# A change to a kernel

A Trainium2 kernel in raw Bass. Each change is traced through the code before it is run; then its result is given, and at the end why.

## The inputs

From the reference program:

~~~python
kernel_name = 'mk_decoder_postln_d1_seqx_r4_95dfd9'
~~~

The reference program's inputs, by name, type and shape:

~~~text
x: float32 [16, 256, 512]
ctx_2048: float32 [16, 256, 512]
L0_attn_Wq: float32 [512, 512]
L0_attn_Wk: float32 [512, 512]
L0_attn_Wv: float32 [512, 512]
L0_attn_Wo: float32 [512, 512]
L0_attn_bo: float32 [512]
L0_attn_lq1: float32 [16]
L0_attn_lq2: float32 [16]
L0_attn_lk1: float32 [16]
L0_attn_lk2: float32 [16]
L0_xattn_decay: float32 [1, 16, 1]
L0_ffn_W_fc: float32 [2048, 512]
L0_ffn_W_proj: float32 [512, 2048]
~~~

## The kernel

This version passes the check below. Parts that the changes do not touch are left out, as marked.

~~~python
from contextlib import ExitStack
import concourse.bass as bass
from concourse import mybir
import numpy as np
F32 = mybir.dt.float32
F32R = mybir.dt.float32r
BF16 = mybir.dt.bfloat16
I32 = mybir.dt.int32
ALU = mybir.AluOpType
ACT = mybir.ActivationFunctionType
AX = mybir.AxisListType.X
P = 128
B, S, D = 16, 256, 512
T = B * S
SB = 512
NSB = T // SB
TT = SB // P
KC = D // P
H = 16
HD = D // H
QD = HD // 2
LANES = P // H
G = SB // LANES
HID = 2048
HC = HID // P
WGROUP = 64
FMAX = float(np.finfo(np.float32).max)
# ... lines 28 to 30 left out
QSCALE = float(QD) ** -0.5
SCAN_SCALE = 2.0 ** -20
SCAN_CLAMP = 2.0 ** 59
SCAN_VAR_MAX = FMAX / D * SCAN_SCALE ** 2
RSQRT_MAGIC = 1597463007.0
# ... lines 36 to 41 stand in the diff
    if m >= 2:
        return [ap]
# ... lines 44 to 48 left out
def program(nc, x_in, ctx_in, wq, wk, wv, wo, bo, lq1, lq2, lk1, lk2, decay, w_fc, w_proj, out):
    x_t = x_in.rearrange("b s d -> (b s) d").rearrange("(i t p) d -> i p t d", i=NSB, p=P)
    ctx_t = ctx_in.rearrange("b s d -> (b s) d").rearrange("(i t p) d -> i p t d", i=NSB, p=P)
# ... lines 52 to 61 stand in the diff
    w2_scr = nc.dram_tensor("w2_scr", [P, HC, D], F32, kind="Internal").ap()
    with ExitStack() as stack:
# ... lines 64 to 71 stand in the diff
                spot[r] = region[r]
        def sb(r, name, shape, dt):
            size = int(np.prod(shape[1:])) * (2 if dt == BF16 else 4)
            where = spot[r]
            spot[r] += (size + 31) // 32 * 32
            return nc.alloc_sbuf_tensor_at(name, shape, dt, offset=where)
# ... lines 78 to 87 left out
        o_ms = sb("s", "o_ms", [P, G], F32)
        o_rs = sb("s", "o_rs", [P, G], F32)
        nt1 = sb("s", "nt1", [P, G], F32)
        nt2 = sb("s", "nt2", [P, G], F32)
        gsum = sb("s", "gsum", [P, 2 * D // WGROUP], F32)
# ... lines 93 to 102 left out
        wh = sb("x", "wh", [P, 3, KC, D], F32R)
        wl = sb("x", "wl", [P, 3, KC, D], F32R)
        xth = sb("x", "xth", [P, KC, SB], F32R)
        xtl = sb("x", "xtl", [P, KC, SB], F32R)
        xa = sb("x", "xa", [P, TT, D], F32)
        f_sb = sb("x", "f_sb", [P, 3, SB], F32)
# ... lines 109 to 124 stand in the diff
        w_raw = sb("y", "w_raw", [P, 4, KC, D], F32)
        wo_st = sb("z", "wo_st", [P, 2, KC, D], F32R)
        restart()
        woh = sb("x", "woh", [P, KC, D], F32R)
        wol = sb("x", "wol", [P, KC, D], F32R)
# ... lines 130 to 149 left out
        ps_f = stack.enter_context(nc.psum_tensor("ps_f", [P, 2, 512], F32))
        ps_s = stack.enter_context(nc.psum_tensor("ps_s", [P, 4, 512], F32))
        ps_o = stack.enter_context(nc.psum_tensor("ps_o", [P, 512], F32))
        ps_t = stack.enter_context(nc.psum_tensor("ps_t", [P, 512], F32))
# ... lines 154 to 158 left out
        zeroed = sem("zeroed")
# ... lines 160 to 163 left out
        f_ps, f_ev = sem("f_ps"), sem("f_ev")
# ... lines 165 to 173 stand in the diff
        av_cp, av_sq = sem("av_cp"), sem("av_sq")
# ... lines 175 to 184 stand in the diff
        wo_ld, bo_ld, dec_ld, w1_ld = (sem(n) for n in ("wo_ld", "bo_ld", "dec_ld", "w1_ld"))
# ... lines 186 to 212 left out
        O_STEPS = 2 + RSQRT_STEPS
# ... lines 214 to 218 left out
        def rsqrt(step, y, x, t1, t2):
            step(nc.vector.tensor_scalar(y.bitcast(I32), x.bitcast(I32), -0.5, RSQRT_MAGIC, ALU.mult, ALU.add))
            for _ in range(3):
# ... lines 222 to 236 stand in the diff
            if isinstance(i, int) and i == 1:
                return ps_f[:, t % 2, :]
            return ps_o[:] if later(i) else (ps_f[:, 0, :], ps_f[:, 1, :], ps_o[:])[t % 3]
        def x2_bank(i, t):
            return ps_t[:] if t % 2 == 0 else ps_o[:] if later(i) else ps_f[:, 1, :]
# ... lines 242 to 257 left out
        def _(sp):
# ... lines 259 to 268 left out
            for part in range(2):
                sp.wait_ge(wtr_hi, 16)
                sp.wait_ge(wtr_lo, 16)
                sp.dma_start(wo_scr[part], wo_st[:, part, :, :].bitcast(F32)).then_inc(wo_wr, 16)
            def hold(*waits):
                for n, (signal, value) in enumerate(waits):
                    if n and not isinstance(value, int):
                        sp.sem_inc(passed, 1)
                    sp.wait_ge(signal, value)
            def f_written(i, chunks):
# ... lines 279 to 309 stand in the diff
            def w2_write(i):
                for r in range(2):
                    hold((wt_ev, at(i, 4, r + 3)))
                    sp.dma_start(w2_scr[:, bass.ds(i * 2 + r, 1), :],
                                 w_st[:, r:r + 1, :]).then_inc(wt_wr[r], 16)
            def body(i, do_2, do_1, do_o, last=False):
                if do_2:
                    v2_load(i - 2)
                if not later(i):
                    sp.dma_start(w_in[:].rearrange("p (r d) -> p r d", d=D), fc_t[i]).then_inc(wt_ld, 16)
                if not last:
                    hold((xt_ps, at(i, 4, 4)))
                    sp.dma_start(xa[:], x_t[i + 1]).then_inc(xa_ld, 16)
                if do_1:
                    first_half_load(i - 1)
                if later(i):
                    hold((wt_ps, at(i, 4, 0)))
                    sp.dma_start(w_in[:].rearrange("p (r d) -> p r d", d=D), fc_t[i]).then_inc(wt_ld, 16)
                    w2_write(i - 1)
# ... lines 329 to 335 stand in the diff
                hold((wt_ps, at(i, 4, 2)))
                sp.dma_start(w_in[:].rearrange("p (b n) -> p b n", b=4), proj_t[i]).then_inc(wt_ld, 16)
                for r in range(2):
                    hold((wt_ev, at(i, 4, r + 1)))
                    sp.dma_start(w1_scr[:, :, bass.ds(i * 256 + r * P, P)],
# ... lines 341 to 350 left out
            def load_first(i):
                sp.dma_start(cx[:], ctx_t[i]).then_inc(cx_ld, 16)
# ... lines 353 to 355 left out
            sp.dma_start(woh[:].bitcast(F32), wo_scr[0]).then_inc(wo_ld, 16)
            sp.dma_start(wol[:].bitcast(F32), wo_scr[1]).then_inc(wo_ld, 16)
            w2_write(NSB - 1)
            hold(*f_written(NSB - 1, (9, 10, 11)), *((w, at(NSB, 32, 0)) for w in wt_wr))
            sp.dma_start(bob[:], bo.rearrange("(a n) -> a n", a=1).to_broadcast([P, D])).then_inc(bo_ld, 16)
            sp.dma_start(xb[:], x_t[0]).then_inc(xb_ld, 16)
# ... lines 362 to 383 stand in the diff
            def body_b(i, prep, fin):
                if fin:
                    hold((o2_done, at(i, TT, 0)))
                    sp.dma_start(out_t[i - 1], res[:]).then_inc(out_wr, 16)
                if prep:
# ... lines 389 to 391 left out
                    sp.dma_start(xb[:], x_t[i + 2]).then_inc(xb_ld, 16)
# ... lines 393 to 402 left out
        def _(pe):
            pe.wait_ge(id_set, 2)
            for n in range(16):
# ... lines 406 to 410 left out
                for c in range(KC):
                    last = nc.tensor.transpose(ps_s[:, n % 4, c * P:(c + 1) * P],
# ... lines 413 to 416 left out
            def x_transpose(i, t):
# ... lines 418 to 427 left out
                for k in range(KC):
                    last = nc.tensor.transpose(x_bank(t)[:, k * P:(k + 1) * P], xa[:, t, k * P:(k + 1) * P], ident[:])
                last.then_inc(xt_ps, 1)
            def project(i, n, beside):
# ... lines 432 to 437 left out
                for k in range(KC):
                    for w, xx in ((wh, xth), (wh, xtl), (wl, xth)):
                        last = nc.tensor.matmul(ps_f[:, n % 2, :], w[:, n // 4, k, cols], xx[:, k, :],
                                                start=(k == 0 and xx is xth and w is wh),
                                                stop=(k == KC - 1 and w is wl))
                    if k == KC - 1:
                        last.then_inc(f_ps, 1)
                    beside(k)
            def scores(i, c, first, end):
                if first == 0:
                    if c % 2 == 0:
                        pe.wait_ge(qbd_ld, at(i, 256, 128 * (c // 2 + 1)))
                    if c == 0:
                        pe.wait_ge(k2_ld, at(i, 16, 16))
                    if c >= 2 or later(i):
                        pe.wait_ge(s_y, at(i, 4, c - 1))
# ... lines 454 to 472 stand in the diff
                            pe.wait_ge(s_y, at(NSB, 4, -1))
                        elif not (isinstance(i, int) and i == NSB - 2):
# ... lines 475 to 488 stand in the diff
                    tiles = TT if u == 0 or isinstance(i, int) and i == NSB - 1 else 2 * TT - 1
                    pe.wait_ge(xt_hi, at(i, TT, tiles))
                    pe.wait_ge(xt_lo, at(i, TT, tiles))
                pe.wait_ge(wt_qs, at(i, 2, u + 1))
                for k in range(4):
# ... lines 494 to 497 left out
                    last = nc.tensor.transpose(ps_t[:, k * P:(k + 1) * P], src, ident[:])
                last.then_inc(wt_ps, 1)
            def woven_scores(i, half, first, end):
                for c in range(2):
                    a, b = max(first - 32 * c, 0), min(end - 32 * c, 32)
                    if a < b:
                        scores(i, 2 * half + c, a, b)
            def woven_mix(i, first, end):
                mix(i, first // 16, first % 16, (end - 1) % 16 + 1)
            def body(i, do_2, do_1, do_o):
                for t in range(TT):
                    x_transpose(i, t)
                    if do_2:
                        woven_scores(i - 2, 1, CUTS_2[t], CUTS_2[t + 1])
                if later(i):
                    w_transpose(i - 1, 1, 0)
                if do_2:
# ... lines 515 to 532 left out
            def ctx_transpose(i, t):
# ... lines 534 to 541 left out
                for k in range(KC):
                    last = nc.tensor.transpose(ps_t[:, k * P:(k + 1) * P], cx[:, t, k * P:(k + 1) * P], ident[:])
                last.then_inc(cx_ps, 1)
            def out_project(i, t, beside=None):
                if t == 0:
                    pe.wait_ge(ot_hi, i + 1)
# ... lines 548 to 559 stand in the diff
                    pe.wait_ge(xx_lo, TT)
# ... lines 561 to 564 left out
                rows = slice(t * P, (t + 1) * P)
                for k in range(KC):
                    for a, w in ((oth, woh), (oth, wol), (otl, woh)):
                        last = nc.tensor.matmul(proj_bank(i, t), a[:, k, rows], w[:, k, :],
# ... lines 569 to 574 left out
            def scan_transpose(i, t):
# ... lines 576 to 580 left out
                for k in range(KC):
                    last = nc.tensor.transpose(ps_t[:, k * P:(k + 1) * P], kv[:, k, t * P:(t + 1) * P], ident[:])
                last.then_inc(rs_ps, 1)
            def x2_transpose(i, t):
                bank = x2_bank(i, t)
# ... lines 586 to 635 left out
            def mean_square(i):
# ... lines 637 to 641 left out
                for t in range(TT):
                    last = nc.tensor.matmul(ps_t[:, t:t + 1], h_acc[:, t * P:(t + 1) * P], ones[:],
# ... lines 644 to 663 left out
            mix(NSB - 2, 2, 0, G // 4)
            x2_transpose(0, 0)
            x2_transpose(0, 1)
            scores(NSB - 1, 3, 0, G // 2)
# ... lines 668 to 674 stand in the diff
                out_project(1, t, lambda k: woven_mix(NSB - 1, 32 * (t - 2) + 8 * k, 32 * (t - 2) + 8 * (k + 1)))
# ... lines 676 to 699 left out
        def _(act):
            for n in range(16):
                act.wait_ge(wtr_ps, n + 1)
                m, k = n // 4, n % 4
                for high, raw in zip(weight_columns(m, weight_part(m, k, wh, 0), True),
                                     weight_columns(m, ps_s[:, k, :], False)):
                    last = nc.scalar.activation(high, raw, ACT.Copy, scale=QSCALE if m == 0 else 1.0)
                last.then_inc(wtr_hi, 1)
            act.wait_ge(lam_step, 2)
            nc.scalar.activation(lexp[:], lsum[:], ACT.Exp).then_inc(lam_exp, 1)
            def x_upper(i, t):
# ... lines 711 to 713 left out
                nc.scalar.activation(xth[:, :, t * P:(t + 1) * P], x_bank(t).rearrange("p (k t) -> p k t", k=KC),
                                     ACT.Copy).then_inc(xt_hi, 1)
            def f_copy(i, n):
# ... lines 717 to 746 stand in the diff
                    act.wait_ge(wt_wr[r], at(i, 32, 16 * u))
                nc.scalar.activation(w_st[:, r, :], ps_t[:], ACT.Copy).then_inc(wt_ev, 1)
            def body(i, do_2, do_1, do_o):
                for t in range(TT):
                    x_upper(i, t)
                if later(i):
# ... lines 753 to 761 stand in the diff
                    if n in W_FIRST:
# ... lines 763 to 770 left out
                        exps(i - 1, 1)
# ... lines 772 to 781 stand in the diff
                    act.wait_ge(op_ps, at(i, TT, 0))
                nc.scalar.activation(oth[:], ot[:], ACT.Copy).then_inc(ot_hi, 1)
            def ctx_square(i, t):
# ... lines 785 to 787 left out
                nc.scalar.activation(kv[:, :, t * P:(t + 1) * P], ps_t[:].rearrange("p (k t) -> p k t", k=KC),
                                     ACT.Square).then_inc(cx_sq, 1)
# ... lines 790 to 861 left out
        def _(v):
            for n in range(16):
# ... lines 864 to 866 left out
                for low, high, raw in zip(weight_columns(m, weight_part(m, k, wl, 1), True),
                                          weight_columns(m, weight_part(m, k, wh, 0), True),
                                          weight_columns(m, ps_s[:, k, :], False)):
                    last = nc.vector.scalar_tensor_tensor(out=low, in0=raw, scalar=QSCALE if m == 0 else 1.0,
# ... lines 871 to 876 left out
            nc.vector.tensor_reduce(out=lsum[:], in_=lprod[:], op=ALU.add, axis=AX).then_inc(lam_step, 1)
            v.wait_ge(lam_exp, 1)
            nc.vector.tensor_tensor(lam[:], lexp[:, 0:1], lexp[:, 1:2], ALU.subtract).then_inc(lam_step, 1)
            v.wait_ge(lam_step, 3)
            nc.vector.tensor_scalar(lam[:], lam[:], LAM_INIT, None, ALU.add).then_inc(lam_step, 1)
            v.wait_ge(lam_step, 4)
            def x_lower(i, t):
                v.wait_ge(xt_ps, at(i, TT, t + 1))
                v.wait_ge(xt_hi, at(i, TT, t + 1))
                cols = slice(t * P, (t + 1) * P)
                nc.vector.tensor_tensor(xtl[:, :, cols], x_bank(t).rearrange("p (k t) -> p k t", k=KC),
                                        xth[:, :, cols].bitcast(F32), ALU.subtract).then_inc(xt_lo, 1)
# ... lines 889 to 901 stand in the diff
                v.wait_ge(s_cap, at(i, 4, c + 1))
                nc.vector.scalar_tensor_tensor(out=y, in0=y, scalar=FMAX,
                                               in1=mx.unsqueeze(2).to_broadcast([P, G // 2, 2 * H]),
                                               op0=ALU.min, op1=ALU.subtract).then_inc(s_sub, 1)
            def soft_second(i, c):
                s, gh = c // 2, c % 2
                groups = slice(gh * (G // 2), (gh + 1) * (G // 2))
                inv = row_inv[:, c % 2, :]
                v.wait_ge(s_exp, at(i, 4, c + 1))
                nc.vector.tensor_reduce(out=row_sum[:, c % 2, :], in_=sc[:, c % 2, :, :], op=ALU.add,
                                        axis=AX).then_inc(s_sum, 1)
# ... lines 913 to 937 stand in the diff
                def step(ins):
                    n[0] += 1
# ... lines 940 to 958 stand in the diff
                if u == 1:
# ... lines 960 to 993 stand in the diff
                v.wait_ge(ot_hi, i + 1)
                if later(i):
                    v.wait_ge(op_ps, at(i, TT, 0))
                nc.vector.tensor_tensor(otl[:], ot[:], oth[:].bitcast(F32), ALU.subtract).then_inc(ot_lo, 1)
            def add_projection(i, t):
                v.wait_ge(op_ps, at(i, TT, t + 1))
                v.wait_ge(xb_bias, at(i, TT, t + 1))
                nc.vector.tensor_tensor(xb[:, t, :], proj_bank(i, t), xb[:, t, :], ALU.add).then_inc(y_done, 1)
                v.wait_ge(y_done, at(i, TT, t + 1))
                nc.vector.bn_stats(stats[:, t, :], xb[:, t, :]).then_inc(y_st, 1)
            def norm(i, sem_, per, first, ready, src, dst, done, eps=LN_EPS, scale=None, var_max=None, parts=stats):
                n = [first]
                def step(ins):
                    n[0] += 1
                    ins.then_inc(sem_, 1)
                    v.wait_ge(sem_, at(i, per, n[0]))
# ... lines 1010 to 1061 left out
            def hidden_rms(i):
                n = [0]
                def step(ins):
                    n[0] += 1
                    ins.then_inc(m_step, 1)
                    v.wait_ge(m_step, at(i, M_STEPS, n[0]))
# ... lines 1068 to 1071 left out
            def add_hidden(i, t):
# ... lines 1073 to 1075 left out
                nc.vector.scalar_tensor_tensor(out=res[:, t, :], in0=res[:, t, :], scalar=h_rs[:, t:t + 1],
                                               in1=x2c[:, t, :], op0=ALU.mult, op1=ALU.add).then_inc(o1_done, 1)
                v.wait_ge(o1_done, at(i, TT, t + 1))
                nc.vector.bn_stats(o_stats[:, t, :], res[:, t, :]).then_inc(o1_st, 1)
            def out_norm(i):
                norm(i, m2_step, N_STEPS_LN, 0, o1_st, res, res, o2_done, parts=o_stats)
# ... lines 1082 to 1087 stand in the diff
            add_projection(0, 0)
            soft_second(NSB - 2, 2)
# ... lines 1090 to 1095 stand in the diff
            for c in (0, 1):
# ... lines 1097 to 1122 stand in the diff
            def body_b(i, prep, fin):
                for j in range(HC):
# ... lines 1125 to 1156 left out
        def _(pool):
            nc.gpsimd.memset(ident[:], 0.0).then_inc(id_set, 1)
            pool.wait_ge(id_set, 1)
            nc.gpsimd.affine_select(out=ident[:], in_=ident[:], compare_op=ALU.not_equal, fill=1.0, base=0,
                                    pattern=[[-1, P]], channel_multiplier=1).then_inc(id_set, 1)
            nc.gpsimd.memset(ones[:], 1.0).then_inc(const_ok, 1)
            pool.wait_ge(wtr_ps, 16)
# ... lines 1164 to 1188 stand in the diff
                        add_bias(i + 1, j)
                    pool.wait_ge(h_done, at(i, HC, j + 1))
                    src = h_sb[:, j % 4, :]
                    if j == 0:
                        if fin:
                            pool.wait_ge(ms_ps, i)
                        nc.gpsimd.tensor_tensor(h_acc[:], src, src, ALU.mult).then_inc(hq_done, 1)
# ... lines 1196 to 1218 left out
~~~

## The check

Each version is built for the chip and then run in the instruction-level simulator with its race detector on. The run must end, and the outputs must be finite and agree with the reference within bounds. A version can fail by a data race, a semaphore race, a deadlock, NaN or inf, wrong values, a read of memory that it has not written, or a refusal by the build. The simulator fills memory that was never written with NaN and refuses most reads of bytes that still belong to an earlier tile. The race detector takes semaphore waits and drains, with what follows from them, as order. Queue order serves between TensorE's matmuls and transposes, except in the row-tile case below; on another engine it does not order a compute instruction's write after an earlier compute instruction's read, whatever the distance. It also counts as data races, when nothing orders them, two engines on one PSUM bank and 32-partition quadrant, reads included; two matmuls from different row tiles of one tiling mode into one bank and quadrant; and two Pool instructions in which different Q7 cores both read or both write the same 16 partitions, the cores being counted from each operand's start partition. A wait on an engine's compute instruction covers its earlier compute instructions. Most reads of SBUF or PSUM bytes last written under another tensor's name are refused, padding included.

## Change 1, to the kernel above

~~~diff
--- before.py
+++ after.py
@@ -36,6 +36,8 @@
 RSQRT_STEPS = 10
 def at(i, per, k):
     return i * per + k
+def lane_slot(t):
+    return (t % 4) * 2 + t // 4
 def later(i):
     return not (isinstance(i, int) and i == 0)
 def weight_columns(m, ap, stored):
@@ -52,10 +54,9 @@
     out_t = out.rearrange("b s d -> (b s) d").rearrange("(i t p) d -> i p t d", i=NSB, p=P)
     fc_t = w_fc.rearrange("(i r p) d -> i p r d", i=NSB, p=P)
     proj_t = w_proj.rearrange("(b p) (i n) -> i p b n", p=P, i=NSB)
-    q_scr = nc.dram_tensor("q_scr", [NSB, LANES, D, G], F32, kind="Internal").ap()
+    q_scr = nc.dram_tensor("q_scr", [NSB, D, SB], F32, kind="Internal").ap()
     k_scr = nc.dram_tensor("k_scr", [NSB, LANES, D, G], F32, kind="Internal").ap()
     v_scr = nc.dram_tensor("v_scr", [NSB, LANES, D, G], F32, kind="Internal").ap()
-    d_scr = nc.dram_tensor("d_scr", [P, H * G], F32, kind="Internal").ap()
     o_scr = nc.dram_tensor("o_scr", [NSB, LANES, D, G], F32, kind="Internal").ap()
     wo_scr = nc.dram_tensor("wo_scr", [2, P, KC, D], F32, kind="Internal").ap()
     w1_scr = nc.dram_tensor("w1_scr", [P, KC, HID], F32, kind="Internal").ap()
@@ -64,8 +65,8 @@
         def sem(name):
             return stack.enter_context(nc.semaphore(name))
         base = (nc.sbuf_base + 31) // 32 * 32
-        region = {"x": base, "y": base + 92 * 1024, "z": base + 124 * 1024,
-                  "c": base + 156 * 1024, "s": base + 202 * 1024}
+        region = {"x": base, "y": base + 90 * 1024, "z": base + 122 * 1024,
+                  "c": base + 154 * 1024, "s": base + 202 * 1024}
         spot = dict(region)
         def restart():
             for r in "xyzc":
@@ -109,16 +110,15 @@
         w_in = sb("x", "w_in", [P, 2 * D], F32)
         w_b = sb("x", "w_b", [P, 2 * D], BF16)
         w_pos = sb("x", "w_pos", [P, 2 * D], BF16)
-        w_neg = sb("x", "w_neg", [P, 2 * D], BF16)
         w_st = sb("x", "w_st", [P, 2, D], F32)
         qbd = sb("y", "qbd", [P, LANES, H, G], F32)
         dbd = sb("z", "dbd", [P, LANES, H, G], F32)
         k2 = sb("c", "k2", [P, 2 * H, G], F32)
         v2 = sb("c", "v2", [P, HD, G], F32)
         sc = sb("c", "sc", [P, 2, G // 2, 2 * H], F32)
-        p1 = sb("c", "p1", [P, H, G], F32)
-        p2 = sb("c", "p2", [P, H, G // 2], F32)
-        diff = sb("c", "diff", [P, H, G], F32)
+        st = sb("c", "st", [P, G // 2, 2 * H], F32)
+        p1 = sb("c", "p1", [P, G, H], F32)
+        dt = sb("c", "dt", [P, H, G], F32)
         o_sb = sb("c", "o_sb", [P, HD, G], F32)
         o_sq = sb("c", "o_sq", [P, 2, SB], F32)
         restart()
@@ -165,9 +165,9 @@
         f_wr = [sem(f"f_wr{n}") for n in range(3)]
         qbd_ld = sem("qbd_ld")
         k2_ld, v2_ld, dbd_ld = sem("k2_ld"), sem("v2_ld"), sem("dbd_ld")
-        d_wr, o_wr = sem("d_wr"), sem("o_wr")
+        d_tr, o_wr = sem("d_tr"), sem("o_wr")
         s_ps = sem("s_ps")
-        s_neg, s_y, s_max, s_cap = sem("s_neg"), sem("s_y"), sem("s_max"), sem("s_cap")
+        s_neg, s_y, s_add, s_max, s_cap = (sem(n) for n in ("s_neg", "s_y", "s_add", "s_max", "s_cap"))
         s_sub, s_exp, s_sum = sem("s_sub"), sem("s_exp"), sem("s_sum")
         s_inv, s_lam, s_p2, s_diff = sem("s_inv"), sem("s_lam"), sem("s_p2"), sem("s_diff")
         av_ps = sem("av_ps")
@@ -175,10 +175,12 @@
         o_red = sem("o_red")
         o_step = sem("o_step")
         o_done = sem("o_done")
+        o_rdy = sem("o_rdy")
         wt_ld = sem("wt_ld")
         wt_b = sem("wt_b")
         wt_step = sem("wt_step")
         wt_pn = sem("wt_pn")
+        wt_sg = sem("wt_sg")
         wt_q, wt_qs = sem("wt_q"), sem("wt_qs")
         wt_ps, wt_ev = sem("wt_ps"), sem("wt_ev")
         wt_wr = [sem(f"wt_wr{n}") for n in range(2)]
@@ -222,15 +224,17 @@
                 step(nc.vector.tensor_tensor(t1, y, y, ALU.mult))
                 step(nc.vector.scalar_tensor_tensor(out=t2, in0=t1, scalar=-0.5, in1=x, op0=ALU.mult, op1=ALU.mult))
                 step(nc.vector.scalar_tensor_tensor(out=y, in0=t2, scalar=1.5, in1=y, op0=ALU.add, op1=ALU.mult))
-        CUTS_2 = [0, 5, 10, 15, 18, 22, 27, 32, 38, 43, 48, 54, 59, 64]
-        CUTS_1 = [0, 0, 0, 7, 13, 20, 26, 33, 39, 46, 52, 58, 64]
-        CUTS_M = [0, 6, 12, 16, 22, 28, 32, 38, 44, 48, 54, 60, 64]
+        CUTS_2 = [0, 0, 32, 32, 32, 32, 32, 32, 32, 32, 32, 32, 32, 64]
+        CUTS_1 = [0, 0, 0, 0, 32, 32, 32, 32, 32, 32, 32, 32, 64]
+        CUTS_M = [0, 0, 0, 0, 16, 16, 32, 32, 32, 32, 48, 48, 64]
         W_FIRST = (7, 8)
         W_SECOND = 1
         def mix_bank(i, c):
             if c % 2 == 0:
                 return ps_f[:, 0, :] if isinstance(i, int) and i == NSB - 2 else ps_s[:, 0, :]
             return ps_o[:]
+        def o_chunk(c):
+            return o_sb[:].rearrange("p e (j g) -> p e j g", j=4)[:, :, :, 4 * c:4 * (c + 1)]
         def x_bank(t):
             return ps_t[:] if t % 2 == 0 else ps_f[:, 0, :]
         def proj_bank(i, t):
@@ -279,31 +283,30 @@
                 return [(f_wr[n % 3], at(i, 64, 16 * (n // 3 + 1))) for n in chunks]
             def q_load(i, s):
                 for t in range(LANES):
-                    sp.dma_start(qbd[H * t:H * (t + 1), t, :, :],
-                                 q_scr[i, t, s * 256:(s + 1) * 256, :].rearrange("(d a) g -> d a g", a=H)
-                                 ).then_inc(qbd_ld, 16)
+                    sp.dma_start(qbd[H * t:H * (t + 1), lane_slot(t), :, :],
+                                 q_scr[i, s * 256:(s + 1) * 256, t * G:(t + 1) * G]
+                                 .rearrange("(d a) g -> d a g", a=H)).then_inc(qbd_ld, 16)
             def k2_load(i):
                 sp.dma_start(k2[:], k_scr[i].rearrange("t (d h) g -> (t d) h g", h=2 * H)).then_inc(k2_ld, 16)
             def v2_load(i):
-                hold(*([(av_ps, at(i, 4, 0))] if later(i) else []),
+                hold(*([(av_ps, at(i, 16, 0))] if later(i) else []),
                      *f_written(i, (9, 10, 11)))
-                sp.dma_start(v2[:], v_scr[i].rearrange("t (h e) g -> (t h) e g", e=HD)).then_inc(v2_ld, 16)
+                for t in range(LANES):
+                    at_t = H * (2 * (t % 4) + t // 4)
+                    sp.dma_start(v2[at_t:at_t + H, :, :],
+                                 v_scr[i, t].rearrange("(h e) g -> h e g", e=HD)).then_inc(v2_ld, 16)
             def first_half_load(i):
-                hold((s_ps, at(i, 4, 0)) if later(i) else (zeroed, 2), *f_written(i, (0, 1, 5, 6, 7)))
+                hold((s_ps, at(i, 16, 0)) if later(i) else (zeroed, 2), *f_written(i, (0, 1, 5, 6, 7)))
                 k2_load(i)
                 q_load(i, 0)
             def second_half_load(i):
-                hold((s_ps, at(i, 4, 2)), *f_written(i, (2, 3)))
+                hold((s_ps, at(i, 16, 8)), *f_written(i, (2, 3)))
                 q_load(i, 1)
-            def diff_write(i):
-                hold((s_diff, at(i, 2, 2)))
-                sp.dma_start(d_scr, diff[:].rearrange("p h g -> p (h g)")).then_inc(d_wr, 16)
             def dbd_load(i):
-                hold((d_wr, at(i, 16, 16)))
+                hold((d_tr, i + 1))
                 for t in range(LANES):
                     sp.dma_start(dbd[H * t:H * (t + 1), t, :, :],
-                                 d_scr[H * t:H * (t + 1), :].rearrange("a (h g) -> h a g", g=G)
-                                 ).then_inc(dbd_ld, 16)
+                                 dt[H * t:H * (t + 1), :, :]).then_inc(dbd_ld, 16)
             def o_write(i):
                 hold((o_done, i + 1))
                 sp.dma_start(o_scr[i].rearrange("t (a e) g -> (t a) e g", e=HD), o_sb[:]).then_inc(o_wr, 16)
@@ -329,7 +332,6 @@
                 if do_o:
                     o_write(i - 3)
                 if do_2:
-                    diff_write(i - 2)
                     dbd_load(i - 2)
                 if do_1:
                     second_half_load(i - 1)
@@ -362,22 +364,20 @@
             v2_load(NSB - 2)
             o_write(NSB - 3)
             first_half_load(NSB - 1)
-            diff_write(NSB - 2)
             dbd_load(NSB - 2)
             second_half_load(NSB - 1)
             hold((ot_hi, 1), (ot_lo, 1), (op_ps, TT), (cx_ps, TT))
             load_first(1)
             hold((x2_done, TT))
             sp.dma_start(xb[:], x_t[1]).then_inc(xb_ld, 16)
-            diff_write(NSB - 1)
             v2_load(NSB - 1)
             dbd_load(NSB - 1)
-            hold((s_ps, at(NSB, 4, 0)))
+            hold((s_ps, at(NSB, 16, 0)))
             for half in (slice(0, 2), slice(2, 4)):
                 sp.dma_start(w1[:, half, :].bitcast(F32), w1_scr[:, half, :]).then_inc(w1_ld, 16)
                 if half.start == 0:
                     o_write(NSB - 2)
-            hold((av_ps, at(NSB, 4, 0)))
+            hold((av_ps, at(NSB, 16, 0)))
             for half in (slice(0, HC // 2), slice(HC // 2, HC)):
                 sp.dma_start(w2[:, half, :].bitcast(F32), w2_scr[:, half, :]).then_inc(w2_ld[half.start > 0], 16)
             o_write(NSB - 1)
@@ -454,19 +454,20 @@
                     before = 0 if isinstance(i, int) and i == NSB - 1 else 3
                     if c == 2 and later(i):
                         pe.wait_ge(av_cp, at(i - 1, 4, before))
-                        pe.wait_ge(av_sq, at(i - 1, 4, before))
-                bank = ps_s[:, 2 * (c % 2):2 * (c % 2) + 2, :].rearrange("p b (g h) -> p (b g) h", h=2 * H)
-                for g in range(first, end):
-                    gg = (c % 2) * (G // 2) + g
-                    last = nc.tensor.matmul(bank[:, g, :], qbd[:, :, :, gg].rearrange("p a b -> p (a b)"),
-                                            k2[:, :, gg], start=True, stop=True)
-                if end == G // 2:
-                    last.then_inc(s_ps, 1)
+                for n in range(first, end):
+                    gq, j = n // 4, n % 4
+                    g = j * 16 + (c % 2) * 8 + gq
+                    last = nc.tensor.matmul(ps_s[32 * j:32 * (j + 1), 2 * (c % 2) + gq // 4,
+                                                 (gq % 4) * P:(gq % 4 + 1) * P],
+                                            k2[:, :, g], qbd[:, :, :, g].rearrange("p a b -> p (a b)"),
+                                            start=True, stop=True)
+                    if gq == 7:
+                        last.then_inc(s_ps, 1)
             def mix(i, c, first, end):
                 if first == 0:
                     if c == 0:
                         pe.wait_ge(dbd_ld, at(i, 128, 128))
-                        pe.wait_ge(v2_ld, at(i, 16, 16))
+                        pe.wait_ge(v2_ld, at(i, 128, 128))
                         if isinstance(i, int) and i == NSB - 2:
                             pe.wait_ge(y_done, TT)
                         if isinstance(i, int) and i == NSB - 1:
@@ -475,14 +476,15 @@
                             pe.wait_ge(s_y, at(i + 1, 4, 1))
                     if c >= 2 or later(i):
                         pe.wait_ge(av_cp, at(i, 4, c - 1))
-                        pe.wait_ge(av_sq, at(i, 4, c - 1))
-                for g in range(first, end):
-                    gg = c * (G // 4) + g
-                    last = nc.tensor.matmul(mix_bank(i, c)[:, g * HD:(g + 1) * HD],
-                                            dbd[:, :, :, gg].rearrange("p a b -> p (a b)"), v2[:, :, gg],
+                for n in range(first, end):
+                    gq, jj = n // 4, n % 4
+                    b8, b7 = jj // 2, jj % 2
+                    last = nc.tensor.matmul(mix_bank(i, c)[32 * jj:32 * (jj + 1), gq * P:(gq + 1) * P],
+                                            v2[:, :, jj * 16 + 4 * c + gq],
+                                            dbd[:, :, :, (4 * c + gq) * 4 + b7 * 2 + b8].rearrange("p a b -> p (a b)"),
                                             start=True, stop=True)
-                if end == G // 4:
-                    last.then_inc(av_ps, 1)
+                    if gq == 3:
+                        last.then_inc(av_ps, 1)
             def w_transpose(i, u, r):
                 pe.wait_ge(wt_ev, at(i, 4, 2 * u + r))
                 if r == 0:
@@ -548,12 +550,10 @@
                     pe.wait_ge(ot_lo, i + 1)
                     if isinstance(i, int) and i == 1:
                         pe.wait_ge(av_cp, at(NSB - 1, 4, -1))
-                        pe.wait_ge(av_sq, at(NSB - 1, 4, -1))
                     if not later(i):
                         pe.wait_ge(wo_ld, 32)
                         pe.wait_ge(f_ev, at(NSB, 12, 0))
                         pe.wait_ge(av_cp, at(NSB - 2, 4, 0))
-                        pe.wait_ge(av_sq, at(NSB - 2, 4, 0))
                 elif isinstance(i, int) and i == 1:
                     pe.wait_ge(y_done, at(i, TT, t - 1))
                     pe.wait_ge(xx_hi, TT)
@@ -668,7 +668,7 @@
             x2_transpose(0, 2)
             x2_transpose(0, 3)
             mix(NSB - 2, 3, 0, G // 4)
-            pe.wait_ge(d_wr, 16 * NSB)
+            pe.wait_ge(d_tr, NSB)
             out_project(1, 0)
             out_project(1, 1)
             for t in (2, 3):
@@ -717,30 +717,37 @@
                 act.wait_ge(f_ps, at(i, 12, n + 1))
                 if n >= 3 or later(i):
                     act.wait_ge(f_wr[n % 3], at(i, 64, 16 * (n // 3)))
-                nc.scalar.activation(f_sb[:, n % 3, :], ps_f[:, n % 2, :], ACT.Copy).then_inc(f_ev, 1)
+                rows = slice((n % 4) * P, (n % 4 + 1) * P)
+                if n < 8:
+                    nc.scalar.activation(f_sb[:, n % 3, :], ps_f[:, n % 2, :], ACT.Copy).then_inc(f_ev, 1)
+                else:
+                    nc.scalar.activation(f_sb[:, n % 3, :].rearrange("p (l m g) -> p l m g", l=LANES, m=4),
+                                         ps_f[:, n % 2, :].rearrange("p (m l g) -> p l m g", l=LANES, m=4),
+                                         ACT.Copy).then_inc(f_ev, 1)
                 act.wait_ge(f_ev, at(i, 12, n + 1))
-                act.dma_start((q_scr, k_scr, v_scr)[n // 4][i, :, (n % 4) * P:(n % 4 + 1) * P, :]
-                              .rearrange("t f g -> f t g"),
-                              f_sb[:, n % 3, :].rearrange("p (t g) -> p t g", g=G)).then_inc(f_wr[n % 3], 16)
+                if n < 4:
+                    act.dma_start(q_scr[i, rows, :], f_sb[:, n % 3, :]).then_inc(f_wr[n % 3], 16)
+                else:
+                    act.dma_start((k_scr, v_scr)[n // 8][i, :, rows, :].rearrange("t f g -> f t g"),
+                                  f_sb[:, n % 3, :].rearrange("p (t g) -> p t g", g=G)).then_inc(f_wr[n % 3], 16)
             def exps(i, c):
                 act.wait_ge(s_sub, at(i, 4, c + 1))
                 nc.scalar.activation(sc[:, c % 2, :, :], sc[:, c % 2, :, :], ACT.Exp).then_inc(s_exp, 1)
             def mixed(i, c):
-                act.wait_ge(av_ps, at(i, 4, c + 1))
-                if c == 0 and later(i):
-                    act.wait_ge(o_wr, at(i, 16, 0))
-                nc.scalar.activation(o_sb[:, :, c * 16:(c + 1) * 16], mix_bank(i, c).rearrange("p (g e) -> p e g", e=HD),
-                                     ACT.Copy).then_inc(av_cp, 1)
+                act.wait_ge(av_cp, at(i, 4, c + 1))
                 if c >= 2:
                     act.wait_ge(o_red, at(i, 4, c - 1))
-                nc.scalar.activation(o_sq[:, c % 2, :], mix_bank(i, c), ACT.Square).then_inc(av_sq, 1)
+                nc.scalar.activation(o_sq[:, c % 2, :].rearrange("p (j g e) -> p j g e", j=4, e=HD),
+                                     o_chunk(c).rearrange("p e j g -> p j g e"), ACT.Square).then_inc(av_sq, 1)
             def w_round(i, u):
                 act.wait_ge(wt_ld, at(i, 32, 16 * (u + 1)))
                 if u == 1:
                     act.wait_ge(wt_pn, at(i, 2, 1))
                 elif later(i):
                     act.wait_ge(wt_pn, at(i, 2, 0))
-                nc.scalar.activation(w_b[:], w_in[:], ACT.Copy).then_inc(wt_b, 1)
+                nc.scalar.activation(w_b[:], w_in[:], ACT.Abs).then_inc(wt_b, 1)
+                act.wait_ge(wt_b, at(i, 2, u + 1))
+                nc.scalar.activation(w_in[:], w_in[:], ACT.Sign).then_inc(wt_sg, 1)
             def w_copy(i, u, r):
                 act.wait_ge(wt_ps, at(i, 4, 2 * u + r + 1))
                 if u == 1 or later(i):
@@ -753,9 +760,10 @@
                     w_copy(i - 1, 1, 0)
                 if do_2:
                     exps(i - 2, 2)
+                if do_o:
+                    mixed(i - 3, 2)
+                    mixed(i - 3, 3)
                 for n in range(12):
-                    if do_2 and n >= 9:
-                        mixed(i - 2, n - 9)
                     f_copy(i, n)
                     if do_2 and n == 2:
                         exps(i - 2, 3)
@@ -772,10 +780,13 @@
                     if n == W_SECOND and later(i):
                         w_copy(i - 1, 1, 1)
                 if do_2:
-                    mixed(i - 2, 3)
+                    mixed(i - 2, 0)
+                    mixed(i - 2, 1)
             phase_a(act, body)
             for r in range(2):
                 w_copy(NSB - 1, 1, r)
+            mixed(NSB - 3, 2)
+            mixed(NSB - 3, 3)
             def out_upper(i):
                 act.wait_ge(ot_ld, at(i, 64, 64))
                 if later(i):
@@ -889,13 +900,16 @@
             def soft_first(i, c):
                 y = sc[:, c % 2, :, :]
                 mx = row_max[:, c % 2, :]
-                bank = ps_s[:, 2 * (c % 2):2 * (c % 2) + 2, :].rearrange("p b (g h) -> p (b g) h", h=2 * H)
-                v.wait_ge(s_ps, at(i, 4, c + 1))
-                nc.vector.tensor_scalar(y, bank, 0.0, -FMAX, ALU.min, ALU.max).then_inc(s_neg, 1)
+                v.wait_ge(s_ps, at(i, 16, 4 * (c + 1)))
+                nc.vector.transpose(st[:].rearrange("p g h -> p (g h)"),
+                                    ps_s[:, 2 * (c % 2):2 * (c % 2) + 2, :].rearrange("p b n -> p (b n)")
+                                    ).then_inc(s_y, 1)
+                v.wait_ge(s_y, at(i, 4, c + 1))
+                nc.vector.tensor_scalar(y, st[:], 0.0, -FMAX, ALU.min, ALU.max).then_inc(s_neg, 1)
                 v.wait_ge(s_neg, at(i, 4, c + 1))
-                nc.vector.scalar_tensor_tensor(out=y, in0=bank, scalar=0.0, in1=y, op0=ALU.max,
-                                               op1=ALU.add).then_inc(s_y, 1)
-                v.wait_ge(s_y, at(i, 4, c + 1))
+                nc.vector.scalar_tensor_tensor(out=y, in0=st[:], scalar=0.0, in1=y, op0=ALU.max,
+                                               op1=ALU.add).then_inc(s_add, 1)
+                v.wait_ge(s_add, at(i, 4, c + 1))
                 nc.vector.tensor_reduce(out=mx, in_=y, op=ALU.max, axis=AX).then_inc(s_max, 1)
                 v.wait_ge(s_max, at(i, 4, c + 1))
                 nc.vector.tensor_scalar(mx, mx, FMAX, None, ALU.min).then_inc(s_cap, 1)
@@ -913,25 +927,36 @@
                 v.wait_ge(s_sum, at(i, 4, c + 1))
                 nc.vector.reciprocal(inv, row_sum[:, c % 2, :]).then_inc(s_inv, 1)
                 v.wait_ge(s_inv, at(i, 4, c + 1))
-                kept = sc[:, c % 2, :, s * H:(s + 1) * H].rearrange("p g h -> p h g")
+                kept = sc[:, c % 2, :, s * H:(s + 1) * H]
                 if s == 0:
-                    nc.vector.tensor_tensor(p1[:, :, groups], kept, inv.unsqueeze(1).to_broadcast([P, H, G // 2]),
+                    nc.vector.tensor_tensor(p1[:, groups, :], kept, inv.unsqueeze(2).to_broadcast([P, G // 2, H]),
                                             ALU.mult).then_inc(s_lam, 1)
                     v.wait_ge(s_lam, at(i, 4, c + 1))
                     return
                 nc.vector.tensor_scalar(inv, inv, lam[:], None, ALU.mult).then_inc(s_lam, 1)
                 v.wait_ge(s_lam, at(i, 4, c + 1))
-                nc.vector.tensor_tensor(p2[:], kept, inv.unsqueeze(1).to_broadcast([P, H, G // 2]),
+                nc.vector.tensor_tensor(st[:, :, 0:H], kept, inv.unsqueeze(2).to_broadcast([P, G // 2, H]),
                                         ALU.mult).then_inc(s_p2, 1)
                 v.wait_ge(s_p2, at(i, 2, gh + 1))
-                if gh == 0 and later(i):
-                    v.wait_ge(d_wr, 16 * i)
-                nc.vector.tensor_tensor(diff[:, :, groups], p1[:, :, groups], p2[:],
+                nc.vector.tensor_tensor(p1[:, groups, :], p1[:, groups, :], st[:, :, 0:H],
                                         ALU.subtract).then_inc(s_diff, 1)
+            def diff_turn(i):
+                v.wait_ge(s_diff, at(i, 2, 2))
+                if later(i):
+                    v.wait_ge(dbd_ld, at(i, 128, 0))
+                nc.vector.transpose(dt[:].rearrange("p a (n m) -> p n m a", m=2),
+                                    p1[:].rearrange("p g h -> p (g h)").rearrange("p (n m a) -> p n m a", m=2, a=H)
+                                    ).then_inc(d_tr, 1)
+            def mixed_turn(i, c):
+                v.wait_ge(av_ps, at(i, 16, 4 * (c + 1)))
+                if c == 0 and later(i):
+                    v.wait_ge(o_wr, at(i, 16, 0))
+                nc.vector.transpose(o_chunk(c).rearrange("p e j g -> p g j e"),
+                                    mix_bank(i, c).rearrange("p (g j e) -> p g j e", g=4, j=4)).then_inc(av_cp, 1)
             def square_sum(i, c):
                 v.wait_ge(av_sq, at(i, 4, c + 1))
-                nc.vector.tensor_reduce(out=o_ms[:, c * 16:(c + 1) * 16],
-                                        in_=o_sq[:, c % 2, :].rearrange("p (g e) -> p g e", e=HD), op=ALU.add,
+                nc.vector.tensor_reduce(out=o_ms[:].rearrange("p (j g) -> p j g", j=4)[:, :, 4 * c:4 * (c + 1)],
+                                        in_=o_sq[:, c % 2, :].rearrange("p (j g e) -> p j g e", j=4, e=HD), op=ALU.add,
                                         axis=AX).then_inc(o_red, 1)
             def rms_scale(i):
                 n = [0]
@@ -940,19 +965,18 @@
                     ins.then_inc(o_step, 1)
                     v.wait_ge(o_step, at(i, O_STEPS, n[0]))
                 v.wait_ge(o_red, at(i, 4, 4))
+                if later(i):
+                    v.wait_ge(o_done, i)
                 step(nc.vector.tensor_scalar(o_ms[:], o_ms[:], 1.0 / HD, LN_EPS, ALU.mult, ALU.add))
                 rsqrt(step, o_rs[:], o_ms[:], nt1[:], nt2[:])
                 step(nc.vector.tensor_scalar(o_rs[:], o_rs[:], 1.0 - LAM_INIT, None, ALU.mult))
                 assert n[0] == O_STEPS
-                v.wait_ge(av_cp, at(i, 4, 4))
-                nc.vector.tensor_tensor(o_sb[:], o_sb[:], o_rs[:].unsqueeze(1).to_broadcast([P, HD, G]),
-                                        ALU.mult).then_inc(o_done, 1)
             def w_signs(i, u):
                 n = [0]
                 def step(ins):
                     n[0] += 1
                     ins.then_inc(wt_step, 1)
-                    v.wait_ge(wt_step, at(i, 8, 4 * u + n[0]))
+                    v.wait_ge(wt_step, at(i, 6, 3 * u + n[0]))
                 wb = w_b[:].rearrange("p (q w) -> p q w", w=WGROUP)
                 thr = gthr[:].unsqueeze(2).to_broadcast([P, 2 * D // WGROUP, WGROUP])
                 v.wait_ge(wt_b, at(i, 2, u + 1))
@@ -960,34 +984,40 @@
                     v.wait_ge(wt_qs, at(i, 2, 1))
                 elif later(i):
                     v.wait_ge(wt_qs, at(i, 2, 0))
-                step(nc.vector.tensor_reduce(out=gsum[:], in_=wb, op=ALU.add, axis=AX, apply_absolute_value=True))
+                step(nc.vector.tensor_reduce(out=gsum[:], in_=wb, op=ALU.add, axis=AX))
                 step(nc.vector.tensor_scalar(gscale[:], gsum[:], 1.0 / WGROUP, 1e-8, ALU.mult, ALU.max))
                 step(nc.vector.tensor_scalar(gthr[:], gscale[:], 257.0 / 512.0, None, ALU.mult))
-                step(nc.vector.tensor_tensor(w_pos[:].rearrange("p (q w) -> p q w", w=WGROUP), wb, thr, ALU.is_gt))
-                nc.vector.scalar_tensor_tensor(out=w_neg[:].rearrange("p (q w) -> p q w", w=WGROUP), in0=wb,
-                                               scalar=-1.0, in1=thr, op0=ALU.mult, op1=ALU.is_gt).then_inc(wt_pn, 1)
+                nc.vector.tensor_tensor(w_pos[:].rearrange("p (q w) -> p q w", w=WGROUP), wb, thr,
+                                        ALU.is_gt).then_inc(wt_pn, 1)
             def body(i, do_2, do_1, do_o):
                 for t in range(TT):
                     x_lower(i, t)
                 if do_2:
                     soft_first(i - 2, 2)
                 if do_o:
+                    square_sum(i - 3, 2)
+                    square_sum(i - 3, 3)
                     rms_scale(i - 3)
                 if do_2:
                     soft_first(i - 2, 3)
                     soft_second(i - 2, 2)
                     soft_second(i - 2, 3)
+                    diff_turn(i - 2)
                 w_signs(i, 0)
                 if do_1:
                     soft_first(i - 1, 0)
                     soft_second(i - 1, 0)
                     soft_first(i - 1, 1)
                     soft_second(i - 1, 1)
-                for c in range(4):
-                    if do_2:
-                        square_sum(i - 2, c)
-                    if c == 1:
-                        w_signs(i, 1)
+                if do_2:
+                    mixed_turn(i - 2, 0)
+                    mixed_turn(i - 2, 1)
+                    square_sum(i - 2, 0)
+                    square_sum(i - 2, 1)
+                w_signs(i, 1)
+                if do_2:
+                    mixed_turn(i - 2, 2)
+                    mixed_turn(i - 2, 3)
             phase_a(v, body)
             def out_lower(i):
                 v.wait_ge(ot_ld, at(i, 64, 64))
@@ -1082,6 +1112,8 @@
             def x1_norm(i):
                 norm(i, n_step, 2 * N_STEPS, 0, y_st, xb, xb, x1_done, scale=SCAN_SCALE)
             v.wait_ge(dec_ld, 64)
+            square_sum(NSB - 3, 2)
+            square_sum(NSB - 3, 3)
             rms_scale(NSB - 3)
             out_lower(0)
             soft_first(NSB - 2, 2)
@@ -1090,6 +1122,7 @@
             add_projection(0, 1)
             soft_first(NSB - 2, 3)
             soft_second(NSB - 2, 3)
+            diff_turn(NSB - 2)
             add_projection(0, 2)
             add_projection(0, 3)
             x1_norm(0)
@@ -1097,26 +1130,33 @@
                 soft_first(NSB - 1, c)
                 soft_second(NSB - 1, c)
                 scan(0, (2 * c, 2 * c + 1))
+            mixed_turn(NSB - 2, 0)
+            mixed_turn(NSB - 2, 1)
             square_sum(NSB - 2, 0)
             square_sum(NSB - 2, 1)
             for t in range(TT):
                 add_scan(0, t)
             soft_first(NSB - 1, 2)
             x2_norm(0)
+            mixed_turn(NSB - 2, 2)
             x2_lower(0, 0)
             x2_lower(0, 1)
             soft_second(NSB - 1, 2)
             out_lower(1)
             soft_first(NSB - 1, 3)
             soft_second(NSB - 1, 3)
+            diff_turn(NSB - 1)
             x2_lower(0, 2)
             x2_lower(0, 3)
+            mixed_turn(NSB - 2, 3)
             square_sum(NSB - 2, 2)
             square_sum(NSB - 2, 3)
             rms_scale(NSB - 2)
             for t in (0, 2):
                 add_projection(1, t)
                 add_projection(1, t + 1)
+                mixed_turn(NSB - 1, t)
+                mixed_turn(NSB - 1, t + 1)
                 square_sum(NSB - 1, t)
                 square_sum(NSB - 1, t + 1)
             rms_scale(NSB - 1)
@@ -1164,25 +1204,35 @@
             nc.gpsimd.memset(qbd[:], 0.0).then_inc(zeroed, 1)
             pool.wait_ge(wo_wr, 32)
             nc.gpsimd.memset(dbd[:], 0.0).then_inc(zeroed, 1)
+            def o_scale(i):
+                pool.wait_ge(o_step, at(i, O_STEPS, O_STEPS))
+                pool.wait_ge(av_cp, at(i, 4, 4))
+                nc.gpsimd.tensor_tensor(o_sb[:], o_sb[:], o_rs[:].unsqueeze(1).to_broadcast([P, HD, G]),
+                                        ALU.mult).then_inc(o_done, 1)
             def body(i, do_2, do_1, do_o):
+                if do_o:
+                    o_scale(i - 3)
                 for u in range(2):
                     pool.wait_ge(wt_pn, at(i, 2, u + 1))
-                    pool.wait_ge(wt_step, at(i, 8, 4 * (u + 1)))
-                    nc.gpsimd.tensor_tensor(w_pos[:], w_pos[:], w_neg[:], ALU.subtract).then_inc(wt_q, 1)
-                    pool.wait_ge(wt_q, at(i, 2, u + 1))
-                    nc.gpsimd.tensor_tensor(w_in[:].rearrange("p (q w) -> p q w", w=WGROUP),
+                    pool.wait_ge(wt_step, at(i, 6, 3 * (u + 1)))
+                    nc.gpsimd.tensor_tensor(w_pos[:].rearrange("p (q w) -> p q w", w=WGROUP),
                                             w_pos[:].rearrange("p (q w) -> p q w", w=WGROUP),
                                             gscale[:].unsqueeze(2).to_broadcast([P, 2 * D // WGROUP, WGROUP]),
-                                            ALU.mult).then_inc(wt_qs, 1)
+                                            ALU.mult).then_inc(wt_q, 1)
+                    pool.wait_ge(wt_q, at(i, 2, u + 1))
+                    pool.wait_ge(wt_sg, at(i, 2, u + 1))
+                    nc.gpsimd.tensor_tensor(w_in[:], w_in[:], w_pos[:], ALU.mult).then_inc(wt_qs, 1)
             phase_a(pool, body)
             def add_bias(i, t):
                 if t == 0:
                     pool.wait_ge(xb_ld, at(i, 16, 16))
                 nc.gpsimd.tensor_tensor(xb[:, t, :], xb[:, t, :], bob[:], ALU.add).then_inc(xb_bias, 1)
+            o_scale(NSB - 3)
             pool.wait_ge(bo_ld, 16)
             for i in range(2):
                 for t in range(TT):
                     add_bias(i, t)
+                o_scale(NSB - 2 + i)
             def body_b(i, prep, fin):
                 for j in range(HC):
                     if j < TT and prep and later(i):
~~~

### Trace

1. Hunks in order.
   - Helpers and DRAM: `lane_slot` is new, `q_scr` becomes [NSB, D, SB], `d_scr` goes.
   - SBUF: region bases move, `w_neg`, `p2` and `diff` go, `st` [P,32,32] and `dt` [P,16,64] arrive, and `p1` becomes [P,G,H].
   - Semaphores: `d_wr` becomes `d_tr`; `s_add` and `wt_sg` arrive (`o_rdy` has no printed use).
   - The CUTS lists become coarse; `o_chunk` is new.
   - SP: `q_load` uses slots, `v2_load` issues 8 DMAs, `dbd_load` reads `dt`, and s_ps/av_ps counts become 16 per block.
   - PE: scores and mix become 32-partition column tiles, four increments per chunk; `av_sq` waits go.
   - ACT: `f_copy` permutes v, `mixed` reads `o_sb`, `w_round` does Abs then Sign.
   - DVE: `soft_first` transposes PSUM into `st`; `soft_second` uses `st` as the product buffer; `diff_turn` and `mixed_turn` are new; `w_signs` has 3 steps.
   - Pool: `o_scale` and a new weight product.

2. Space. Region c spans 202-154 = 48 KiB. Sizes per partition: k2 8192, v2 8192, sc 8192, st 4096, p1 4096, dt 4096, o_sb 8192, o_sq 4096, total 49152 = 48 KiB. It fits exactly. Region x loses 2 KiB with `w_neg`, matching the 2 KiB shift of y, z and c.

3. Do the score tiles keep lanes and groups right? `g = j*16 + (c%2)*8 + gq` puts 32 head rows at partitions 32j and 128 columns (slot, a). The DVE transposes 32×32 blocks, so partition becomes 32j + 16*(slot%2) + a and the group index becomes gq*4 + slot//2. With `lane_slot(t)` = (t%4)*2 + t//4, lane 5 has slot 3: parity 1, block 1, as t//4 = 1 and t%4 = 1 require. Correct.

4. Does the mix undo that? `diff_turn` puts pair (n, m) at partition 32j+16m+h, index 2n+b, with b = t//4. `v2_load` puts v_scr lane l = (t%2)*4+j at slot 2j + t%2, and `f_copy` sends token lane t, quarter j to l = (t%2)*4+j, position (t//2)*16+g16. Mix reads v2 index jj*16+4c+gq with jj = 2*b8+b7 = t//2, and dbd index (4c+gq)*4+b7*2+b8. `mixed_turn` lands at partition 32jj+16m+a = 16t+a and column j*16+4c+g. The mapping is consistent.

5. Score and mix tiles use all 128 input rows and differ only in column tile. The Trainium skill's PSUM page says different column tiles may share a bank on disjoint partitions. s_ps is raised at gq 7 for j = 0..3: 4 per chunk, 16 per block, matching `at(i, 16, 4 * (c + 1))`. av_ps counts alike. v2_ld: 8 × 16 = 128, matching.

6. Is `dbd` overwritten while mix(i-1) reads it? The SP queue runs `v2_load(i)` first, which holds on av_ps 16*i, then `dbd_load(i)`. Is `dt` overwritten while the DMA reads it? `diff_turn` waits dbd_ld 128*i. Both close.

7. `p1`: `diff_turn(i-2)` reads it and `soft_second(i-1, 0)` writes it. Between them, `w_signs(i, 0)` waits on wt_step raised by later DVE instructions, which cover the earlier read. In the tail, `add_projection` waits on y_done. Closed.

8. `st` is one buffer where `p2` and `sc` used to separate the chunks. Its writers are the transpose in `soft_first` and the product in `soft_second` with s == 1. Its last reader in `soft_second` is the subtract `nc.vector.tensor_tensor(p1[:, groups, :], p1[:, groups, :], st[:, :, 0:H], ...).then_inc(s_diff, 1)`, after which no wait is printed. Who orders the next transpose after that read?
   - Steady body: `soft_first(i-2, 3)` runs before `soft_second(i-2, 2)`. The product of chunk 3 follows its s_sum wait, which covers the chunk 2 subtract. `diff_turn` then waits s_diff 2. Closed.
   - Tail, block NSB-2: `soft_second(NSB-2, 2)`, then `add_projection(0, 1)`, which waits on y_done raised by a later DVE instruction, then `soft_first(NSB-2, 3)`. Closed.
   - Tail, block NSB-1 (NSB = 8, so i = 7): `soft_second(NSB-1, 2)`, `out_lower(1)`, `soft_first(NSB-1, 3)`. The subtract raises s_diff from 14 to 15. `out_lower(1)` waits ot_ld 128, ot_hi 2 and op_ps 4, then issues the `otl` subtract with no wait on itself. `soft_first` waits s_ps 7*16+16 = 128 and then writes all of `st`.

9. Could one of those waits imply s_diff 15? The only printed waiter on s_diff is `diff_turn`, at 16, later on this queue. PE's `scores(NSB-1, 3, 0, G // 2)` waits on s_y for chunk 1. Just before it stands `x2_transpose(0, 1)`, which needs x2_done and y_done, raised by DVE instructions issued before `soft_second(NSB-1, 2)`. `out_project(1, ...)`, which waits for ot_lo, follows the scores on PE. op_ps 4 belongs to the earlier projection. ot_hi 2 comes from ACT; its order is partly left out, but to carry this order ACT would need a DVE increment made at or after the subtract and before the transpose: only s_diff 15 and ot_lo 2 exist. ot_lo 2 itself follows ot_hi 2. No printed line turns s_diff 15 into a wait before the transpose.

10. So the transpose writes `st` after an unordered read of the same bytes on DVE. The check says queue order on that engine does not order a write after an earlier read. The Trainium skill's VectorE page likewise says that the drain between operations is not a data fence. The other buffers in this stretch do not rescue it: s_lam and s_p2 are raised before the subtract.

11. The cuts. `woven_mix(i, 0, 0)` would evaluate `(end - 1) % 16 + 1` = 16 and issue a whole chunk, and the new `CUTS_M` has equal neighbours (0,0 and 16,16 and 32,32). `woven_scores` guards with `a < b`; `woven_mix` does not. The call site is left out, so a guard there cannot be excluded. Without one, chunk 0 would be rewritten in its bank with av_ps already at its target, while `mixed_turn` reads that bank, again an unordered access.

12. Remaining places. Weights: `w_in` gets Sign only after wt_b, and Pool multiplies after wt_sg and wt_q; Abs makes the sum without the absolute flag equal. `o_scale` waits for all o_step and av_cp counts; the next `mixed_turn` at c == 0 waits o_wr. `o_rs` is rewritten after `v.wait_ge(o_done, i)`. The printed orders of `mixed`, `square_sum` and `o_scale` show no cycle.

13. Weighing: the remapped arithmetic holds and space fits. The `st` reuse in the tail between `soft_second(NSB-1, 2)` and `soft_first(NSB-1, 3)` is an unordered write after read on every schedule as the detector counts order. The empty-cut concern is possible and, if met, points to the same class earlier. The forecast is a data race.

Verdict before the run: it fails with a data race (chance of passing: 8 in 100).

### Result

The version failed with a data race.

~~~text
RaceCondition: Single-core race (core 0)
WRITE(v2_87) without proper synchronization with prior op READ(v2_87) which is PE instruction #820, but this WRITE is only synchronized with PE instructions through #816. The current op is SDMA packets on HWDGE queue of SP (qSPDynamicHW) engines 0,1,2,3,4,5,6,7,8,9,10,11,12,13,14,15 (#84 on engine 0).
Prior Instruction I-1699 :  PE Matmult out=[dt.float32@ps_o_set:[[512, 32], [1, 128]]] in=[dt.float32@dbd_85_set+16:[[8192, 128], [64, 128]], dt.float32@v2_87_set+4:[[2048, 128], [64, 32]]] start_tensor_calc=True stop_tensor_calc=True tile_size=(128, 32) tile_position=(0, 0) 
Current Instruction I-273 :  SP DMACopy out=[dt.float32@v2_87_set:[[2048, 16], [1, 2048]], R64[SP_bcreg0_lo:SP_bcreg0_hi]] in=[dt.float32@v_scr_set:R[SP_tmp_271][[2048, 16], [1, 2048]], R64[SP_bcreg0_lo:SP_bcreg0_hi]] queue=qSPDynamicHW mode=Copy oob_is_err=True cce_op=AluOpType.bypass single_packet=False ant_dge_precooked=True  update:S[v2_ld]+=16
~~~

## Trying a fix

Step 11: the fourth issue of chunk 0 brings `av_ps` to 16 at PE #816; three projection matmuls later, empty cut (16, 16) issues chunk 1, whose read of `v2+4` is #820. Empty cuts must issue nothing. Steps 8 to 10 also require a wait on `s_diff`.

~~~diff
--- before.py
+++ after.py
@@ -506,5 +506,6 @@
                         scores(i, 2 * half + c, a, b)
             def woven_mix(i, first, end):
-                mix(i, first // 16, first % 16, (end - 1) % 16 + 1)
+                if first < end:
+                    mix(i, first // 16, first % 16, (end - 1) % 16 + 1)
             def body(i, do_2, do_1, do_o):
                 for t in range(TT):
@@ -941,4 +942,5 @@
                 nc.vector.tensor_tensor(p1[:, groups, :], p1[:, groups, :], st[:, :, 0:H],
                                         ALU.subtract).then_inc(s_diff, 1)
+                v.wait_ge(s_diff, at(i, 2, gh + 1))
             def diff_turn(i):
                 v.wait_ge(s_diff, at(i, 2, 2))
~~~

With the guard each mix chunk is issued once, so `av_ps` rises by exactly 16 per block and `v2_load` waits for every read of the previous block. The added wait uses the subtract's own count, 2i + gh + 1, so it cannot deadlock, and it orders every later write of `st`. Space is unchanged. The remaining risk is a hidden fault in left-out waits or the bf16 rounding of the new weight product; a pass is more likely than not. Chance of passing: 68 in 100.

The patched version passed the check.

The run confirms that the guard and the `s_diff` wait together pass; nothing was run on a chip. The guard cures the reported fault. The `s_diff` wait was not tested alone, so its need is not proven. It makes the first wait in `diff_turn` redundant; a wait before the transpose in `soft_first` would also serve. "Three projection matmuls later" guessed at the left-out call site.

## Why change 1 failed

The rule that decides the case is the check's own: a semaphore wait orders only what its count stands for. `(av_ps, at(i, 16, 0))` stands for the reads of `v2` only if each chunk is issued once per block. The old `CUTS_M` never repeated a value, so the unguarded `woven_mix` never met an empty range. A chip would likely be harmed too: the wait really is met before the reads finish, and the Trainium skill's overview says engines synchronize only through semaphores.

The trace in hindsight. Right outcome, wrong cause ranked first: step 13 put the `st` reuse ahead and called the empty cut only "possible". Step 11 had the real arithmetic, but followed it to `mixed_turn` reading the bank, not to `v2_load`, and missed the fourth equal pair, 48, 48. Step 5 is false in "av_ps counts alike", that is 16 per block: with the empty cuts issued, a block raises more. Step 6 closed `dbd` on that false count, "holds on av_ps 16*i", and did not ask about `v2`, which the same hold guards. Step 11 left the call site open as unprinted; the result makes it likely that no guard stood there. The `st` fault of steps 8 to 10 was not the one reported. The patched version adds its wait in the same patch, so whether the checker would have reported it was not run.

To carry over. When a list of loop cuts gains equal neighbours, evaluate the index arithmetic on the empty range, for example (0 - 1) % 16 + 1, and recount every semaphore that the loop body raises before closing a wait on it.
